# A change to a kernel

A Trainium2 kernel in raw Bass. Each change is traced through the code before it is run; then its result is given, and at the end why.

## The inputs

From the reference program:

~~~python
kernel_name = 'mk_pixart_resid_d2_seqx_r8_bb6ec2'
~~~

The reference program's inputs, by name, type and shape:

~~~text
x: float32 [32, 64, 128]
cond_1024: float32 [32, 128]
ctx_1024: float32 [32, 64, 128]
L0_xcond_W_attn: float32 [64, 256]
L0_xcond_b_attn: float32 [64]
L0_xcond_W_comb: float32 [128, 256]
L0_xcond_b_comb: float32 [128]
L0_xcond_W_ih: float32 [128, 128]
L0_xcond_b_ih: float32 [128]
L0_xcond_W_hh: float32 [128, 128]
L0_xcond_b_hh: float32 [128]
L0_xcond_W_out: float32 [128, 128]
L0_xcond_b_out: float32 [128]
L0_ffn_router_w: float32 [64, 128]
L0_ffn_e_bias: float32 [64]
L0_ffn_Wg: float32 [64, 128, 64]
L0_ffn_Wu: float32 [64, 128, 64]
L0_ffn_Wd: float32 [64, 64, 128]
L0_ffn_SWg: float32 [128, 128]
L0_ffn_SWu: float32 [128, 128]
L0_ffn_SWd: float32 [128, 128]
L1_xcond_attn1_wq: float32 [128, 1024]
L1_xcond_attn1_wk: float32 [128, 1024]
L1_xcond_attn1_wv: float32 [128, 1024]
L1_xcond_attn1_wo: float32 [1024, 128]
L1_xcond_attn1_bo: float32 [128]
L1_xcond_attn2_wq: float32 [128, 1024]
L1_xcond_attn2_wk: float32 [128, 1024]
L1_xcond_attn2_wv: float32 [128, 1024]
L1_xcond_attn2_wo: float32 [1024, 128]
L1_xcond_attn2_bo: float32 [128]
L1_xcond_ff_w1: float32 [128, 1024]
L1_xcond_ff_b1: float32 [1024]
L1_xcond_ff_w2: float32 [512, 128]
L1_xcond_ff_b2: float32 [128]
L1_xcond_norm1_w: float32 [128, 256]
L1_xcond_norm1_b: float32 [256]
L1_xcond_norm2_w: float32 [128, 256]
L1_xcond_norm2_b: float32 [256]
L1_xcond_norm3_w: float32 [128, 256]
L1_xcond_norm3_b: float32 [256]
L1_ffn_weight: float32 [128, 128]
L1_ffn_disha: float32 [64, 128]
~~~

## The kernel

This version passes the check below. Parts that the changes do not touch are left out, as marked.

~~~python
from contextlib import ExitStack
import concourse.bass as bass
from concourse import mybir
F32 = mybir.dt.float32
F16 = mybir.dt.float16
BF16 = mybir.dt.bfloat16
ALU = mybir.AluOpType
ACT = mybir.ActivationFunctionType
AX_X = mybir.AxisListType.X
P = 128
EPS = 1e-5
HALVES = ((0, 0), (0, 1), (1, 0))
SPLIT = 4097.0
WSCALE = 16.0
TAKEN = -3.0e38
IDLE_GAPS = 4
# ... lines 17 to 30 left out
    def settle(self, ins):
        self.mark(ins)
        self.engine.wait_ge(self.sem, self.base + self.n)
def build(nc, ins, out):
    B, T, D = ins["x"].shape
    L = ins["ctx_1024"].shape[1]
    E, _, I = ins["L0_ffn_Wg"].shape
    TL = P // B
    NT = T // TL
    CH = 4
    TPC = NT // CH
    SPC = T // CH
    CT = SPC * B
    PAIRS = E // 2
    NPAIR = B // 2
# ... lines 46 to 51 left out
    FC = ins["L1_xcond_ff_w2"].shape[0] // P
    assert D == P and L == 64 and I == 64 and CT == 512 and H == 16 and TPC == 4
    ctx = ExitStack()
    with ctx:
        def sb(name, shape, dt=F32):
            return ctx.enter_context(nc.sbuf_tensor(name, shape, dt))
        def sem(name):
            return ctx.enter_context(nc.semaphore(name))
        ident = sb("ident", [P, P])
        identb = sb("identb", [P, P], BF16)
        ones_row = sb("ones_row", [1, P])
        ebmask = sb("ebmask", [P, B])
# ... lines 64 to 71 left out
        raw_attn, raw_comb = w12[0:L, 0:2 * D], w12[:, 2 * D:4 * D]
        raw_ih, raw_hh, raw_out, raw_ffn = (w12[:, i * P:(i + 1) * P] for i in range(4, 8))
        raw_cond, raw_router = w12[0:B, 8 * P:9 * P], w12[0:E, 9 * P:10 * P]
        battn_row = sb("battn_row", [1, 2 * L])
        bout_row = sb("bout_row", [1, P])
        bcomb = sb("bcomb", [P, 1])
        b2col = sb("b2col", [P, 2])
        bh = sb("bh", [P, 1])
# ... lines 80 to 82 left out
        w_attnT = sb("w_attnT", [P, 2, 2 * L])
        w_T = sb("w_T", [P, 4, P])
        w_T2 = sb("w_T2", [P, 2 * P + B + E])
        w_outT, condT, w_routerT = w_T2[:, 0:P], w_T2[:, 2 * P:2 * P + B], w_T2[:, 2 * P + B:]
        ctxT = sb("ctxT", [P, B * L])
        encC = sb("encC", [P, 2, NPAIR, P], F16)
        wg = sb("wg", [P, PAIRS, 2, P], F16)
        wu = sb("wu", [P, PAIRS, 2, P], F16)
        wd = sb("wd", [P, PAIRS, P])
        swgu = sb("swgu", [P, 2, 2, P], F16)
        swd = sb("swd", [P, P])
# ... lines 94 to 100 left out
        ss = sb("ss", [P, 6, B])
        xtok = sb("xtok", [P, NT, P])
        xn = sb("xn", [P, NT, P])
        coef_rows = nc.dram_tensor("coef_rows", [CH, E, CT], F32).ap()
        coef_wide = xn[:, :, :].rearrange("p (d n) t -> p d (n t)", d=2)
        cen = sb("cen", [P, NT, P])
        xnT = sb("xnT", [P, NT * P])
# ... lines 108 to 114 stand in the diff
        wg_f, wu_f = (w[:, :, :, :].rearrange("p n x d -> p (n x d)").bitcast(F32) for w in (wg, wu))
        raw_qk = wu_f.rearrange("p (a n) -> p a n", a=4)
# ... lines 117 to 127 stand in the diff
        incl = sb("incl", [P, NT])
        excl = sb("excl", [P, NT])
        blocks = sb("blocks", [P, CT])
        xn2_next = blocks
        bsum = sb("bsum", [P, 2, TPC])
# ... lines 133 to 136 left out
        xn2_halves = xnT[:, :].bitcast(F16)
        def xn2_half(m, x):
            return xn2_halves[:, bass.ds(m * 2 * CT + x * CT, CT)]
# ... lines 140 to 157 left out
        thcb = sb("thcb", [P, 2, 2, CT])
        th = thcb[:, 0]
        ctx_tok = thcb[:, :, :, :].rearrange("p a b (n d) -> p (a b n) d", d=P)
        ga = ex[:, 2, :]
        gu = ex[:, 3:5, :]
        hid = ex[:, 5:7, :]
# ... lines 164 to 177 left out
                 "B": feed("B", wu_f, tiles(wg_f[:, 0:CT]), tiles(wg_f[:, CT:2 * CT]), wg_f[:, 2 * CT:3 * CT],
                           few[:, 9 * TPC:18 * TPC], (7, 1, 4))}
# ... lines 180 to 185 left out
        halves_of += [[wu[:, 4 * c:4 * c + 4, x, :] for x in range(2)] for c in range(8)]
        SHARED = 8
        WEIGHTS = len(halves_of)
        def landed(eng, c):
            eng.wait_ge(s[f"landed{c % SLOTS}"], 16 * (c // SLOTS + 1 + (c % SLOTS == SHARED % SLOTS and c >= SHARED)))
        def landing_view(c):
            return landing[:, c % SLOTS, 0:2 * P if c == SHARED else CT].rearrange("p (n d) -> p n d", d=P)
        enc_f = encC[:, :, :, :].rearrange("p x j d -> p (x j d)").bitcast(F32)
        QUADS = NPAIR // 4
        STAGES = ((0, 0), (1, 0), (0, 1), (2, 0), (1, 1), (3, 0), (2, 1), (3, 1))
# ... lines 196 to 205 left out
        a_PT = xnT[:, 0:1024].bitcast(F16).rearrange("p (x m y) -> p x m y", x=2, y=P)
# ... lines 207 to 217 left out
        def source(n):
            k, g, a, j = item(n)
            return (a_c[:, crossed(k) % 2] if a else a_h[:, k % 2])[:, :, j * P:(j + 1) * P]
        ps = ctx.enter_context(nc.psum_tensor("ps", [P, 8, 512], F32))
        s = {n: sem(n) for n in (
# ... lines 223 to 229 stand in the diff
            "pro_dve", "gu_ps", "th_ready", "gu_ready", "hid_ready", "y_ready", "x2_ready",
            "unit_dve",
            "wv_in", "wo_in",
            *(f"a_{y}" for y in (
                "x2T", "x2", "xin", "stats", "rstd", "nrm", "nT", "hm", "h32", "h_hi", "h_lo", "c_hi", "c_lo",
                "G", "G_hi", "G_lo", "S", "max", "sub", "exp", "sum", "P", "PT", "PT_hi", "PT_lo",
                "Z", "Z_hi", "Z_copy", "Z_lo", "O", "OT", "W", "res", "dve", "pool")),
            "f_up", "f_gelu", "f_hid", "f_dve", "f_pool", "f_out",
            *(f"f_{x}_{y}" for x in "AB" for y in ("stats", "rstd", "norm", "nT", "hT", "down", "nT2", "n2", "last")))}
        def apart(eng):
# ... lines 240 to 250 stand in the diff
        groups.append(("rnn_w_in", [(0, tr(raw_attn[:, 0:D])), (L, tr(raw_attn[:, 0:D])),
                                    (2 * L, tr(raw_attn[:, D:])), (3 * L, tr(raw_attn[:, D:]))],
                       w_attnT[:, :, :].rearrange("p a b -> p (a b)"), None))
        groups.append(("rnn_w_in", [(0, tr(raw_comb[:, 0:D])), (P, tr(raw_comb[:, D:])), (2 * P, tr(raw_ih[:, :])),
                                    (3 * P, tr(raw_hh[:, :]))], w_T[:, :, :].rearrange("p a b -> p (a b)"), None))
        groups.append(("rnn_w_in", [(0, tr(raw_out[:, :])), (P, tr(raw_ffn[:, :])), (2 * P, tr(raw_cond[:, :])),
                                    (2 * P + B, tr(raw_router[:, :]))], w_T2[:, :], None))
# ... lines 258 to 260 left out
        for g in range(4):
            groups.append(("none", [(i * P, ("m", ctxT[:, (4 * g + i) * P:(4 * g + i + 1) * P], w_T[:, 1, :]))
                                    for i in range(4)],
                           tuple(encC[:, x, 4 * g:4 * g + 4, :] for x in range(2)), 3 + g))
        for g in range(4):
            groups.append(("xn_ready", [(i * P, tr(xn[:, 4 * g + i, :])) for i in range(4)],
                           xnT[:, g * 512:(g + 1) * 512], None))
# ... lines 268 to 281 left out
        groups.append(("norm_in", [(j * B, ("m", norm_w[:, j // 2, (j % 2) * P:(j % 2 + 1) * P], condT))
# ... lines 283 to 296 left out
        def splits(g):
            return isinstance(groups[g][2], tuple)
# ... lines 299 to 301 left out
        def evacuated(eng, g):
            eng.wait_ge(s[setup_sem[g]], setup_count[g])
        def all_evacuated(eng, g):
            for name in ("setup_dve", "setup_act"):
                if name in setup_sem[:g + 1]:
                    eng.wait_ge(s[name], setup_sem[:g + 1].count(name))
        def setup_bank(g):
            return bank(g % 8 if g < N_RNN else (g - N_RNN) % 4)
        late_gaps = [*range(0, 33, 2), *(gap for gap in range(34, 50) if gap % IDLE_GAPS)]
        LATE = {gap: N_RNN + i for i, gap in enumerate(late_gaps)}
        assert len(LATE) == N_SETUP - N_RNN
        LATE_OUT = {gap + (gap % 4 == 0): g for gap, g in LATE.items()}
# ... lines 314 to 325 left out
        def evac(eng, copy, g):
            dst = groups[g][2]
            eng.wait_ge(s["setup_ps"], g + 1)
            copy(dst, setup_bank(g)[:, 0:width(groups[g][1])]).then_inc(s[setup_sem[g]], 1)
        GAPS = IDLE_GAPS * SPC
        STOPS = {40: 0, 44: 1, 48: 2, 52: 3, 56: "sum", 57: "count", 58: "keep", 60: "scales"}
        PRO = {0: "project", 1: "residual", 2: "stats", 5: "norm", 6: "x1T", 7: "xn2T", 9: "router",
# ... lines 333 to 352 stand in the diff
            return range(GAPS if m is not None or tail is None else END_GAP - GAPS + 1)
        block = ctx.enter_context(nc.Block())
        @block.sync
        def _(sp):
            xv = ins["x"].rearrange("b (n t) d -> t b n d", t=TL)
            for tl in range(TL):
                sp.dma_start(xtok[tl * B:(tl + 1) * B, :, :], xv[tl]).then_inc(s["x_in"], 16)
            for a in range(2):
                sp.dma_start(ctx_tok[a * L:(a + 1) * L, :, :],
                             ins["ctx_1024"].rearrange("(j a) l d -> a l j d", a=2)[a]).then_inc(s["ctx_in"], 16)
            for a in range(2):
                for j, w in enumerate(("wq", "wk")):
                    sp.dma_start(raw_qk[:, 2 * a + j, :], ins[f"L1_xcond_attn{a + 1}_{w}"]).then_inc(s["qk_in"], 16)
            for a in range(2):
                sp.dma_start(wv32[:, a, :], ins[f"L1_xcond_attn{a + 1}_wv"]).then_inc(s["wv_in"], 16)
            sp.dma_start(swd[:, :], ins["L0_ffn_SWd"]).then_inc(s["moe_w_in"], 16)
# ... lines 369 to 387 left out
            for a in range(2):
                sp.dma_start(wd[a * I:(a + 1) * I, :, :],
# ... lines 390 to 397 left out
            def coef_pass(m):
                sp.wait_ge(s["coefT_ready"], m + 1)
                rows = coef_rows[bass.ds(m, 1), :, :].rearrange("o e t -> (o e) t")
                sp.dma_start(rows, coefT).then_inc(s["coef_stored"], 16)
                sp.wait_ge(s["coef_stored"], 16 * (m + 1))
                for d in range(PAIRS // 2):
                    if d >= 2:
                        sp.wait_ge(s["hid_ready"], m * UNITS + 2 * d - 2)
                    elif not first(m):
                        sp.wait_ge(s["hid_ready"], m * UNITS - 3 + 2 * d)
# ... lines 408 to 412 left out
            sp.wait_ge(s["exact_ready"], CH * 17)
# ... lines 414 to 418 left out
            with sp.Fori(0, CH) as j:
                sp.wait_ge(s["f_out"], j + 1)
                sp.dma_start(outv[:, bass.ts(j, TPC), :], x2tok[:, bass.ts(j, TPC), :]).then_inc(s["out_stored"], 16)
            sp.wait_ge(s["out_stored"], 16 * CH)
# ... lines 423 to 427 left out
        def _(pool):
            chain = [0]
            def settle(ins_):
                chain[0] += 1
                ins_.then_inc(s["pool_chain"], 1)
                pool.wait_ge(s["pool_chain"], chain[0])
# ... lines 434 to 460 left out
            nc.gpsimd.memset(ones_row[:, :], 1.0).then_inc(s["consts_ready"], 2)
# ... lines 462 to 464 left out
            def pool_chunk(k, c):
                c0 = c * TPC
                def tok(t):
                    return t[:, bass.ds(c0, TPC), :]
                def col(v):
                    return v[:, bass.ds(c0, TPC)].unsqueeze(2).broadcast_to([P, TPC, P])
# ... lines 471 to 473 left out
                add, sub, mul = ALU.add, ALU.subtract, ALU.mult
                for o, a, b, op in ((t, q, split_b, mul), (u, t, q, sub), (qh, t, u, sub), (ql, q, qh, sub),
                                    (p, q, col(den), mul), (t, qh, col(den_hi), mul), (t, t, p, sub),
                                    (w, qh, col(den_lo), mul), (t, t, w, add), (w, ql, col(den_hi), mul),
                                    (t, t, w, add), (w, ql, col(den_lo), mul), (t, t, w, add),
                                    (e, tok(cen), p, sub), (e, e, t, sub), (e, e, col(rden), mul)):
# ... lines 480 to 484 left out
            with pool.Fori(0, CH) as c:
# ... lines 486 to 488 left out
            def unit(m, n):
                done = m * UNITS + n
                pool.wait_ge(s["gu_ready"], done + 1)
                if n < PAIRS:
                    pool.wait_ge(s[f"coef_in{n // 2 % 2}"], 32 * (m * (PAIRS // 4) + n // 4 + 1))
                if others(m, n) is not None:
# ... lines 495 to 501 stand in the diff
                    if m is not None and PRO.get(gap) == "stats":
                        t = Tally(pool, s["rstd_ready"], 2)
                        t.round(m)
                        pool.wait_ge(s["stats_ready"], m + 1)
                        t.settle(nc.gpsimd.tensor_tensor(rstd[:, :], mv[:, :, 1], k_eps.broadcast_to([P, TPC]), ALU.add))
                        t.mark(nc.gpsimd.tensor_tensor(rstd[:, :], rstd[:, :], k_rsqrt.broadcast_to([P, TPC]), ALU.pow))
                    for chunk, n in units_at(gap, m, tail, 1):
                        unit(chunk, n)
            stages(pool, stage)
            pool.wait_ge(s["x2_ready"], CH)
# ... lines 512 to 516 left out
            def prep_rstd(k):
                g, a = STAGES[k]
                add, mul, pow_ = ALU.add, ALU.mult, ALU.pow
# ... lines 520 to 544 left out
            def normalise(n, u):
                pool.wait_ge(s["a_sum"], 2 * n + u + 1)
                half = a_P[:, 4 * u:4 * u + 4]
                nc.gpsimd.tensor_tensor(half, half, a_sum[:, u, :].rearrange("p (m b) -> p m b", b=2).unsqueeze(3)
                                        .broadcast_to([P, 4, 2, 64]), ALU.mult).then_inc(s["a_P"], 1)
# ... lines 550 to 556 left out
            for n in range(ITEMS):
                k, g, a, j = item(n)
                ahead = k + 1 < len(STAGES)
# ... lines 560 to 578 left out
        def _(act):
# ... lines 580 to 583 left out
            for t in range(2):
                act.dma_start(battn_row[:, t * L:(t + 1) * L], ins["L0_xcond_b_attn"].unsqueeze(0)).then_inc(s["rnn_w_in"], 16)
            act.dma_start(bout_row[:, :], ins["L0_xcond_b_out"].unsqueeze(0)).then_inc(s["rnn_w_in"], 16)
            act.dma_start(bcomb[:, :], ins["L0_xcond_b_comb"].unsqueeze(1)).then_inc(s["rnn_w_in"], 16)
# ... lines 588 to 598 left out
            copy = nc.scalar.copy
            def setup(g):
                evac(act, copy, g)
            for g in range(N_RNN):
                if setup_sem[g] == "setup_act":
                    setup(g)
# ... lines 605 to 621 stand in the diff
                    all_evacuated(act, N_SETUP - 1)
                    nc.scalar.copy(xT[:, :, bass.ds(m * SPC, SPC)].rearrange("p b t -> p t b"),
                                   bank(7).rearrange("p (t b) -> p t b", b=B)).then_inc(s["x1T_ready"], 1)
                elif p == "router":
                    act.wait_ge(s["router_ps"], m + 1)
                    nc.scalar.activation(ez[:, :, :], bank(7)[:, 0:TPC * E].rearrange("p (n e) -> p n e", e=E),
                                         ACT.Exp, scale=-1.0).then_inc(s["ez_ready"], 1)
            def unit(m, n):
                if n == 0:
                    act.wait_ge(s["coefT_ps"], m + 1)
                    if not first(m):
                        act.wait_ge(s["coef_stored"], 16 * m)
                    nc.scalar.copy(coefT, bank(7)[0:E, :]).then_inc(s["coefT_ready"], 1)
                done = m * UNITS + n
# ... lines 636 to 646 stand in the diff
                        if place == 0:
                            rnn_exp(k, st)
                        elif place == 3:
                            rnn_tanh(k, st)
                    if first(k) and gap in SPLITS:
                        c = SPLITS[gap]
                        landed(act, c)
                        nc.scalar.activation(halves_of[c][0], landing_view(c), ACT.Copy, scale=WSCALE)\
                          .then_inc(s["weights_hi"], 1)
                    if first(k) and gap in LATE_OUT and setup_sem[LATE_OUT[gap]] == "setup_act":
                        setup(LATE_OUT[gap])
                    if m is not None and gap in PRO:
                        part(m, PRO[gap])
                    for chunk, n in units_at(gap, m, tail):
                        unit(chunk, n)
            evacuated(act, 2)
            nc.scalar.copy(Hc[:, SPC - 1, :], condT).then_inc(s["h_ready"], 1)
            all_evacuated(act, N_RNN - 1)
            stages(act, stage)
            act.wait_ge(s["x2_ready"], CH)
            def prep_x2(k):
                g = STAGES[k][0]
                act.wait_ge(s["a_x2T"], g + 1)
                nc.scalar.copy(x2tok[:, 4 * g:4 * g + 4, :], bank(6 if k < 2 else 7).rearrange("p (j d) -> p j d", d=P))\
                  .then_inc(s["a_x2"], 1)
            def prep_h_hi(k):
                act.wait_ge(s["a_h32"], k + 1)
                nc.scalar.copy(a_h[:, k % 2, 0], a_h32).then_inc(s["a_h_hi"], 1)
            def prep_c_hi(k):
# ... lines 676 to 679 left out
                nc.scalar.copy(a_c[:, i % 2, 0], ctxT[:, 4 * g * P:4 * (g + 1) * P]).then_inc(s["a_c_hi"], 1)
# ... lines 681 to 704 left out
            def exps(n, u):
# ... lines 706 to 708 left out
                nc.scalar.activation(a_P[:, 4 * u:4 * u + 4], bank(4 + u).rearrange("p (m b k) -> p m b k", b=2, k=64),
                                     ACT.Exp, scale=1.0 / DH ** 0.5).then_inc(s["a_exp"], 1)
# ... lines 711 to 741 left out
            with act.Fori(0, CH // 2) as j:
                for u in range(2 * FC):
                    x, c = "AB"[u // FC], u % FC
                    act.wait_ge(s["f_up"], (j * 2 * FC + u) * 2 + 2)
                    nc.scalar.activation(feeds[x]["th"][:, c, :], bank(up_banks(u)[1]), ACT.Gelu,
                                         bias=b1c[:, FC + c:FC + c + 1]).then_inc(s["f_gelu"], 1)
                for x in "AB":
                    act.wait_ge(s[f"f_{x}_nT2"], j + 1)
                    nc.scalar.copy(feeds[x]["xnT"], bank(feeds[x]["norm_bank"])).then_inc(s[f"f_{x}_n2"], 1)
        @block.vector
        def _(dve):
            V = nc.vector
            chain = [0]
            def settle(ins_):
                chain[0] += 1
                ins_.then_inc(s["dve_setup"], 1)
                dve.wait_ge(s["dve_setup"], chain[0])
            add, sub, mul = ALU.add, ALU.subtract, ALU.mult
            dve.wait_ge(s["x_in"], 16 * TL)
# ... lines 761 to 786 left out
            def split(hi, lo, a, t, u):
                settle(V.tensor_scalar(t, a, SPLIT, None, mul))
                settle(V.tensor_tensor(u, t, a, sub))
                settle(V.tensor_tensor(hi, t, u, sub))
                settle(V.tensor_tensor(lo, a, hi, sub))
# ... lines 792 to 794 left out
            settle(V.tensor_tensor(f[3], f[3], f[2], sub))
# ... lines 796 to 800 left out
            settle(V.tensor_tensor(f[5], var, f[2], sub))
            settle(V.tensor_tensor(f[5], f[5], f[3], sub))
            settle(V.reciprocal(f[6], den))
# ... lines 804 to 807 left out
            settle(V.reciprocal(rden, den))
# ... lines 809 to 816 left out
            settle(V.tensor_tensor(bh[:, :], b2col[:, 0:1], b2col[:, 1:2], add))
# ... lines 818 to 820 left out
            dve.wait_ge(s["norm_in"], 16 * 8)
            evacuated(dve, 2)
            settle(V.tensor_tensor(w_eff[:, :], w_T2[:, P:2 * P], dd[:, :], add))
            rt = Tally(dve, s["rnn_dve"], SPC)
# ... lines 825 to 850 stand in the diff
                    dve.wait_ge(s["exact_ready"], (p + 1) * 17)
                    settle(V.tensor_tensor_scan(blocks[:, :], blockmask[:, :],
                                                cen[:, :, :].rearrange("p n d -> p (n d)")[:, p * CT:(p + 1) * CT],
                                                0.0, mul, add))
                    b4 = blocks[:, :].rearrange("p (n k x) -> p n k x", k=4, x=32)[:, :, :, 31]
# ... lines 856 to 859 left out
                elif p == "sum":
                    settle(V.tensor_tensor_scan(incl[:, :], blockmask[:, 1:1 + NT], flags[:, :], 0.0, mul, add))
                    V.tensor_tensor(excl[:, :], incl[:, :], flags[:, :], sub).then_inc(s["flags_ready"], 1)
# ... lines 863 to 870 left out
            def part(m, p):
                if p == "residual":
                    dve.wait_ge(s["wout_ps"], m + 1)
                    dve.wait_ge(s["exact_ready"], CH * 17)
                    for t in range(TPC):
                        pt.mark(V.scalar_tensor_tensor(x1c[:, t, :], bank(7)[:, t * P:(t + 1) * P], keep[:, bass.ds(m * TPC + t, 1)],
                                                       xtok[:, bass.ds(m * TPC + t, 1), :].rearrange("p n d -> p (n d)"),
# ... lines 878 to 897 left out
                elif p == "router":
# ... lines 899 to 901 left out
                    V.tensor_tensor(xn2_half(m, 1), xn2_next[:, :], xn2_half(m, 0), sub).then_inc(s["xn2T_ready"], 1)
                elif isinstance(p, tuple):
                    route(m, p[1])
            def route(m, i):
# ... lines 906 to 933 left out
                elif i == 8:
                    pt.settle(V.tensor_reduce(grank[:, :, :], ga_, AX_X, add))
# ... lines 936 to 949 left out
                elif i == 10:
# ... lines 951 to 953 left out
                    pt.settle(V.tensor_reduce(csum[:, :], coef[:, :, :], AX_X, add))
                    pt.settle(V.tensor_scalar(csum[:, :], csum[:, :], 1e-20, None, add))
                    pt.settle(V.reciprocal(csum[:, :], csum[:, :]))
                else:
                    pt.settle(V.tensor_scalar(csum[:, :], csum[:, :], 2.5 * 0.5 / WSCALE ** 2, None, mul))
# ... lines 959 to 975 stand in the diff
                dve.wait_ge(s["x1T_ready"], m + 1)
                V.tensor_tensor(dst, dst, bank(5).rearrange("p (t b) -> p t b", b=B), add)\
                 .then_inc(s["x2_ready"], 1)
            def stage(k, m, tail, recur):
                if recur:
                    rt.round(k)
                if m is not None:
                    pt.round(m)
                for gap in gaps_of(m, tail):
# ... lines 985 to 990 stand in the diff
                        V.scalar_tensor_tensor(halves_of[c][1], landing_view(c), WSCALE, halves_of[c][0], mul, sub)\
                         .then_inc(s["weights_lo"], 1)
                    if first(k) and gap in LATE_OUT and setup_sem[LATE_OUT[gap]] == "setup_dve":
                        setup(LATE_OUT[gap])
                    if first(k) and gap in STOPS:
                        stops(STOPS[gap])
                    if m is not None and gap in PRO:
                        part(m, PRO[gap])
# ... lines 999 to 1005 stand in the diff
            def a_mark(ins_):
                a_chain[0] += 1
                ins_.then_inc(s["a_dve"], 1)
            def a_settled():
# ... lines 1010 to 1027 left out
            def prep_norm(k):
# ... lines 1029 to 1032 left out
                for j in range(4):
                    last = V.tensor_scalar(a_nrm[:, j, :], (a2tok if a else x2tok)[:, 4 * g + j, :], a_mv[:, j, 0:1],
                                           a_rs[:, 2, j:j + 1], sub, mul)
# ... lines 1036 to 1038 left out
            def prep_h32(k, part):
                g, a = STAGES[k]
                scale, shift = (ss[:, 2 * a + i, 8 * g:8 * g + 8].unsqueeze(2).broadcast_to([P, 8, 64]) for i in range(2))
                h8 = a_h32.rearrange("p (b t) -> p b t", t=64)
                dve.wait_ge(s["a_nT"], k + 1)
                if part == 0:
                    V.tensor_tensor(h8, bank(7).rearrange("p (b t) -> p b t", t=64), scale, mul).then_inc(s["a_hm"], 1)
# ... lines 1046 to 1048 left out
            def prep_h_low(k):
                dve.wait_ge(s["a_h_hi"], k + 1)
                V.tensor_tensor(a_h[:, k % 2, 1], a_h32, a_h[:, k % 2, 0], sub).then_inc(s["a_h_lo"], 1)
            def residual(k):
# ... lines 1053 to 1056 left out
                rows = a2tok[:, 4 * g:4 * g + 4, :]
                V.tensor_tensor(rows, bank(7).rearrange("p (j d) -> p j d", d=P), rows, add).then_inc(s["a_res"], 1)
            def G_low(n, b):
                dve.wait_ge(s["a_G_hi"], 4 * n + b + 1)
                lo, hi = (a_Gs[n % 2][:, x, :, 4 * b:4 * b + 4, :].rearrange("p b h q -> p h b q") for x in (1, 0))
                V.tensor_tensor(lo, bank(b).rearrange("p (h b q) -> p h b q", h=4, b=2), hi, sub).then_inc(s["a_G_lo"], 1)
            def PT_low(n, u):
                dve.wait_ge(s["a_PT_hi"], 2 * n + u + 1)
                lo, hi = (a_PT[:, x, 4 * u:4 * u + 4, :] for x in (1, 0))
                V.tensor_tensor(lo, bank(6 + u).rearrange("p (m y) -> p m y", y=P), hi, sub).then_inc(s["a_PT_lo"], 1)
# ... lines 1067 to 1070 left out
            def sums(n, u):
# ... lines 1072 to 1076 left out
                V.reciprocal(a_sum[:, u, :], a_sum[:, u, :]).then_inc(s["a_sum"], 1)
# ... lines 1078 to 1089 left out
            for n in range(-1, ITEMS + 1):
                k, j = divmod(n, 4)
                ahead = 0 <= k < len(STAGES) - 1
# ... lines 1093 to 1125 left out
            with dve.Fori(0, CH // 2) as j:
# ... lines 1127 to 1144 left out
                def chunk(x):
# ... lines 1146 to 1152 left out
                for x in "AB":
# ... lines 1154 to 1156 left out
                    scale, shift = (ss[:, n, bass.ds(chunk(x) * 8, 8)].unsqueeze(2).broadcast_to([P, 8, T]) for n in (4, 5))
# ... lines 1158 to 1165 left out
                    V.scalar_tensor_tensor(t["hid"][:, c, :], bank(up_banks(u)[0]), b1c[:, c:c + 1], t["th"][:, c, :],
                                           add, mul).then_inc(s["f_hid"], 1)
# ... lines 1168 to 1173 left out
                for x in "AB":
                    t = feeds[x]
                    dve.wait_ge(s[f"f_{x}_last"], j + 1)
                    V.tensor_tensor(x2tok[:, bass.ds(chunk(x) * TPC, TPC), :], t["x3"], tiles(bank(t["last_bank"])), add)\
# ... lines 1178 to 1181 left out
        def _(pe):
            mm = nc.tensor.matmul
            need = {"rnn_w_in": 16 * RNN_DMAS, "ctx_in": 32, "xn_ready": 1, "qk_in": 64, "wv_in": 32, "wo_in": 32,
                    "norm_in": 16 * 8}
            def setup(g):
# ... lines 1187 to 1189 left out
                if after is not None:
# ... lines 1191 to 1195 left out
                for n, (col, item) in enumerate(items):
                    if item[0] == "t":
                        in_ = item[1]
                        k = in_.shape[0]
                        last = nc.tensor.transpose(setup_bank(g)[:, col:col + k], in_, ident[0:k, 0:k])
                    else:
                        last = mm(setup_bank(g)[:, col:col + item[2].shape[-1]], item[1], item[2], start=True, stop=True)
                last.then_inc(s["setup_ps"], 1)
            pe.wait_ge(s["ident_ready"], 1)
            for g in range(N_RNN):
# ... lines 1206 to 1254 stand in the diff
                    if not first(m):
                        pe.wait_ge(s["coefT_ready"], m)
                    for t in range(TPC):
                        hs = Hc[:, t * TL:(t + 1) * TL, :].rearrange("p t b -> p (t b)")
                        mm(bank(7)[:, t * P:(t + 1) * P], hs, w_outT, start=True, stop=False)
                        last = mm(bank(7)[:, t * P:(t + 1) * P], ones_row[:, :], bout_row[:, :], start=False, stop=True)
                    last.then_inc(s["wout_ps"], 1)
                elif p in ("x1T", "xn2T"):
# ... lines 1263 to 1266 left out
                    for t in range(TPC):
                        last = nc.tensor.transpose(bank(7)[:, t * P:(t + 1) * P],
                                                   (x1c if p == "x1T" else xn2c)[:, t, :], ident[:, :])
                    last.then_inc(s["tr_ready"], 1)
                elif p == "router":
                    pe.wait_ge(s["xn2_next_ready"], m + 1)
                    for t in range(TPC):
                        last = mm(bank(7)[:, t * E:(t + 1) * E], xn2_next[:, t * P:(t + 1) * P], w_routerT,
                                  start=True, stop=True)
                    last.then_inc(s["router_ps"], 1)
                elif p == "coefT":
                    pe.wait_ge(s["coef_ready"], m + 1)
                    for t in range(TPC):
                        last = mm(bank(7)[0:E, t * P:(t + 1) * P], left[:, t, :], ident[:, :], start=True, stop=True)
                    last.then_inc(s["coefT_ps"], 1)
            def unit(m, n):
                if n == 0:
                    pe.wait_ge(s["xn2T_ready"], 2 * m + 2)
                    pe.wait_ge(s["weights_lo"], WEIGHTS)
# ... lines 1286 to 1292 stand in the diff
                last.then_inc(s["gu_ps"], 1)
            def down(m, n):
# ... lines 1295 to 1301 stand in the diff
                    st, place = divmod(gap, IDLE_GAPS)
                    if recur:
                        rnn(k, st, place)
                    if first(k) and gap in LATE:
                        setup(LATE[gap])
                    if first(k) and STOPS.get(gap) == "count":
                        pe.wait_ge(s["flags_ready"], 1)
                        mm(bank(3)[:, 0:NT], upto[:, :], flags[:, :], start=True, stop=False)
                        mm(bank(3)[:, 0:NT], same[:, :], excl[:, :], start=False, stop=True).then_inc(s["cnt_ready"], 1)
                    if m is not None and gap in PRO:
                        part(m, PRO[gap])
                    for chunk, n in units_at(gap, m, tail, 5):
                        down(chunk, n)
                    for chunk, n in units_at(gap, m, tail):
                        unit(chunk, n)
            stages(pe, stage)
            pe.wait_ge(s["att_w_in"], 16 * ATT_DMAS)
            pe.wait_ge(s["x2_ready"], CH)
            def prep_x2T(k):
                g, b = STAGES[k][0], 6 if k < 2 else 7
                for j in range(4):
                    last = nc.tensor.transpose(bank(b)[:, j * P:(j + 1) * P],
                                               xT[:, 8 * g + 2 * j:8 * g + 2 * j + 2, :].rearrange("p b t -> p (b t)"), ident[:, :])
                last.then_inc(s["a_x2T"], 1)
            def prep_nT(k):
                pe.wait_ge(s["a_nrm"], k + 1)
                for j in range(4):
                    last = nc.tensor.transpose(bank(7)[:, j * P:(j + 1) * P], a_nrm[:, j, :], ident[:, :])
                last.then_inc(s["a_nT"], 1)
            def back(k):
                for j in range(4):
                    last = nc.tensor.transpose(bank(7)[:, j * P:(j + 1) * P], a_OT[:, k % 2, j * P:(j + 1) * P], ident[:, :])
# ... lines 1334 to 1345 left out
            def S(n, u):
# ... lines 1347 to 1351 left out
                for m_ in range(4):
                    hp = 4 * u + m_
                    for b in range(2):
                        for i, (x, v) in enumerate(HALVES):
                            c = (2 * m_ + b) * 64
                            m = mm(bank(4 + u)[:, c:c + 64], a_Gs[n % 2][:, x, b, 2 * hp:2 * hp + 2, :].rearrange("p h q -> p (h q)"),
                                   src[:, v, b * 64:(b + 1) * 64], start=(m_ == 0 and b == 0 and i == 0), stop=False,
                                   skip_group_check=True)
                m.then_inc(s["a_S"], 1)
            def less_max(n, u):
                pe.wait_ge(s["a_max"], 2 * n + u + 1)
                mm(bank(4 + u).rearrange("p (c k) -> p c k", k=64), identb[:, :],
                   a_max[:, u, :].unsqueeze(2).broadcast_to([P, HP, 64]), start=False, stop=True,
                   skip_group_check=True).then_inc(s["a_sub"], 1)
# ... lines 1366 to 1496 left out
~~~

## The check

Each version is built for the chip and then run in the instruction-level simulator with its race detector on. The run must end, and the outputs must be finite and agree with the reference within bounds. A version can fail by a data race, a semaphore race, a deadlock, NaN or inf, wrong values, a read of memory that it has not written, or a refusal by the build. The simulator fills memory that was never written with NaN and refuses most reads of bytes that still belong to an earlier tile.

## Change 1, to the kernel above

~~~diff
--- before.py
+++ after.py
@@ -108,7 +108,6 @@
         xT = sb("xT", [P, B, T])
         wv32 = xT[:, :, :].rearrange("p (a b) t -> p a (b t)", a=2)
         Hc = sb("Hc", [P, SPC, B])
-        xnc = sb("xnc", [P, CT])
         small = sb("small", [P, 24, NT])
         (mean, var, den, rden, den_hi, den_lo) = (small[:, i, :] for i in range(6))
         ex = sb("ex", [P, 7, CT])
@@ -117,11 +116,11 @@
         raw_o = wu_f[:, 0:2 * HP * P].rearrange("p (a i n) -> p a i n", a=2, i=HP)
         wvT = wu_f[:, 2 * HP * P:4 * HP * P].rearrange("p (a i n) -> p a i n", a=2, i=HP)
         big = wd[:, :, :].rearrange("p (a b) d -> p a b d", a=4)
-        e_sb = sb("e_sb", [B, 2 * L])
-        nmax = sb("nmax", [B, 1])
-        esum = sb("esum", [B, 1])
-        rsum = sb("rsum", [B, 1])
-        diag = sb("diag", [B, B])
+        e_sb = sb("e_sb", [P, 2 * L])
+        nmax = sb("nmax", [P, 1])
+        esum = sb("esum", [P, 1])
+        rsum = sb("rsum", [P, 1])
+        diag = sb("diag", [P, B])
         eb = sb("eb", [P, 2, B], F16)
         comb = sb("comb", [P, B])
         flags = sb("flags", [P, NT])
@@ -223,7 +222,7 @@
             "ident_ready", "consts_ready", "waited_apart", "coef_stored", "coef_in0", "coef_in1", "x_in", "rnn_w_in", "ctx_in", "moe_w_in", "weights_hi", "weights_lo",
             *(f"landed{i}" for i in range(4)), "att_w_in", "qk_in", "norm_in", "out_stored",
             "setup_ps", "setup_dve", "setup_act", "split_hi", "dve_setup", "den0_ready", "den_ready", "xn_ready", "pool_chain", "exact_ready",
-            "xnc_ready", "logits_ready", "nmax_ready", "exp_ready", "diag_ready", "eT_ready", "eb_hi", "eb_lo",
+            "logits_ready", "nmax_ready", "exp_ready", "diag_ready", "eT_ready", "eb_hi", "eb_lo",
             "comb_ps_ready", "comb_ready", "hn_ready", "h_ready", "rnn_dve",
             "wout_ps", "flags_ready", "cnt_ready", "stats_ready", "rstd_ready", "norm_ready", "tr_ready",
             "x1T_ready", "xn2_next_ready", "xn2T_ready", "router_ps", "ez_ready", "coef_ready", "coefT_ps", "coefT_ready",
@@ -240,11 +239,13 @@
             eng.sem_inc(s["waited_apart"], 1)
         def bank(i):
             return ps[:, i, :]
-        def step_banks(k):
-            return (7, 6, 5, 4) if first(k) else (6, 6, 6, 6)
+        X_BANK, Y_BANK = 6, 4
         def first(k):
             return isinstance(k, int) and k == 0
-        COMB, ET, HN = (slice(2 * L + i * B, 2 * L + (i + 1) * B) for i in range(3))
+        ET, HN = slice(0, B), slice(B, 2 * B)
+        LOGITS = slice(TL * B, TL * B + 2 * L)
+        def rows(st):
+            return slice(st % TL * B, (st % TL + 1) * B)
         groups = []
         def tr(in_):
             return ("t", in_)
@@ -333,20 +334,21 @@
                **{gap: ("route", i) for i, gap in enumerate(g for g in range(10, 26) if g % IDLE_GAPS)}, 26: "coefT"}
         UNITS = PAIRS + 1
         U0 = 28
-        unit_gap = [U0 + 2 * min(n, PAIRS - 1) for n in range(UNITS)]
+        unit_gap = [U0 + 2 * n - (n == PAIRS) for n in range(UNITS)]
         END_GAP = unit_gap[-1] + 6
         def units_at(gap, m, tail, delay=0):
             return [(chunk, n) for chunk, g in ((tail, gap + GAPS), (m, gap)) if chunk is not None
                     for n in range(UNITS) if unit_gap[n] + delay == g]
         def others(m, n):
-            if isinstance(m, int) and m == 0 and n < 2:
-                return None
-            return m * UNITS + n - (1 if n else 0)
+            done = m * UNITS + n
+            return done - 1 if done >= 2 else None
+        def side(m, n):
+            return (m * UNITS + n) % 2
         def stages(eng, stage):
             stage(0, None, None, True)
             stage(1, 0, None, True)
-            with eng.Fori(0, CH - 2) as j:
-                stage(j + 2, j + 1, j, True)
+            for k in range(2, CH):
+                stage(k, k - 1, k - 2, True)
             stage(CH, CH - 1, CH - 2, False)
             stage(CH + 1, None, CH - 1, False)
         def gaps_of(m, tail):
@@ -495,7 +497,7 @@
                     pool.wait_ge(s["y_ready"], others(m, n))
                 wide = coef_wide[:, n // 2 % 2, n % 2 * CT:(n % 2 + 1) * CT]
                 other = wide if n < PAIRS else k_shared.broadcast_to([P, CT])
-                nc.gpsimd.tensor_tensor(hid[:, n % 2, :], gu[:, n % 2, :], other, ALU.mult)\
+                nc.gpsimd.tensor_tensor(hid[:, side(m, n), :], gu[:, side(m, n), :], other, ALU.mult)\
                   .then_inc(s["hid_ready"], 1)
             def stage(k, m, tail, recur):
                 for gap in gaps_of(m, tail):
@@ -605,17 +607,14 @@
             def rnn_exp(k, st):
                 t = k * SPC + st
                 act.wait_ge(s["nmax_ready"], t + 1)
-                nc.scalar.activation(e_sb[:, :], bank(step_banks(k)[0])[0:B, 0:2 * L], ACT.Exp, bias=nmax[:, :],
-                                     accum_out=esum[:, :]).then_inc(s["exp_ready"], 1)
+                r = rows(st)
+                nc.scalar.activation(e_sb[r, :], bank(X_BANK)[r, LOGITS], ACT.Exp, bias=nmax[r, :],
+                                     accum_out=esum[r, :]).then_inc(s["exp_ready"], 1)
             def rnn_tanh(k, st):
                 t = k * SPC + st
                 act.wait_ge(s["hn_ready"], t + 1)
-                nc.scalar.activation(Hc[:, st, :], bank(step_banks(k)[3])[:, HN], ACT.Tanh, bias=bh[:, :])\
+                nc.scalar.activation(Hc[:, st, :], bank(Y_BANK)[:, HN], ACT.Tanh, bias=bh[:, :])\
                   .then_inc(s["h_ready"], 1)
-            def xn_chunk(k):
-                if not first(k):
-                    act.wait_ge(s["hn_ready"], k * SPC)
-                nc.scalar.copy(xnc[:, :], xnT[:, bass.ds(k * CT, CT)]).then_inc(s["xnc_ready"], 1)
             def part(m, p):
                 if p == "x1T":
                     act.wait_ge(s["tr_ready"], 2 * m + 1)
@@ -636,11 +635,9 @@
                 act.wait_ge(s["gu_ps"], done + 1)
                 if others(m, n) is not None:
                     act.wait_ge(s["gu_ready"], others(m, n))
-                nc.scalar.activation(th[:, n % 2, :], bank(n % 2), ACT.Tanh, scale=0.5 / WSCALE)\
+                nc.scalar.activation(th[:, side(m, n), :], bank(side(m, n)), ACT.Tanh, scale=0.5 / WSCALE)\
                   .then_inc(s["th_ready"], 1)
             def stage(k, m, tail, recur):
-                if recur:
-                    xn_chunk(k)
                 for gap in gaps_of(m, tail):
                     st, place = divmod(gap, IDLE_GAPS)
                     if recur:
@@ -825,26 +822,26 @@
             pt = Tally(dve, s["pro_dve"], 74)
             def rnn(k, st, place):
                 t = k * SPC + st
-                logits_bank, comb_bank, eT_bank, _ = (bank(i) for i in step_banks(k))
+                x_bank, eT, r = bank(X_BANK), bank(Y_BANK)[:, ET], rows(st)
                 if place == 0:
                     dve.wait_ge(s["logits_ready"], t + 1)
-                    V.tensor_reduce(nmax[:, :], logits_bank[0:B, 0:L], AX_X, ALU.max, negate=True)\
+                    V.tensor_reduce(nmax[r, :], x_bank[r, LOGITS.start:LOGITS.start + L], AX_X, ALU.max, negate=True)\
                      .then_inc(s["nmax_ready"], 1)
                 elif place == 1:
                     dve.wait_ge(s["exp_ready"], t + 1)
-                    rt.settle(V.reciprocal(rsum[:, :], esum[:, :]))
-                    V.tensor_scalar(diag[:, :], ident[0:B, 0:B], rsum[:, :], 2.0, mul, mul)\
+                    rt.settle(V.reciprocal(rsum[r, :], esum[r, :]))
+                    V.tensor_scalar(diag[r, :], ident[r, r], rsum[r, :], 2.0, mul, mul)\
                      .then_inc(s["diag_ready"], 1)
                     dve.wait_ge(s["eT_ready"], t + 1)
-                    V.tensor_tensor(eb[:, 0, :], eT_bank[:, ET], ebmask[:, :], mul).then_inc(s["eb_hi"], 1)
+                    V.tensor_tensor(eb[:, 0, :], eT, ebmask[:, :], mul).then_inc(s["eb_hi"], 1)
                     dve.wait_ge(s["eb_hi"], t + 1)
                     for a in range(2):
-                        r = slice(a * L, (a + 1) * L)
-                        V.tensor_tensor(eb[r, 1, a::2], eT_bank[r, ET][:, a::2], eb[r, 0, a::2], sub)\
+                        half = slice(a * L, (a + 1) * L)
+                        V.tensor_tensor(eb[half, 1, a::2], eT[half, a::2], eb[half, 0, a::2], sub)\
                          .then_inc(s["eb_lo"], 1)
                 elif place == 2:
                     dve.wait_ge(s["comb_ps_ready"], t + 1)
-                    V.tensor_scalar(comb[:, :], comb_bank[:, COMB], bcomb[:, :], 0.0, add, ALU.max)\
+                    V.tensor_scalar(comb[:, :], x_bank[:, rows(st)], bcomb[:, :], 0.0, add, ALU.max)\
                      .then_inc(s["comb_ready"], 1)
             def stops(p):
                 if isinstance(p, int):
@@ -959,17 +956,19 @@
                     V.tensor_tensor(coef_pairs, coef[:, :, :].rearrange("p t (n a) -> p t n a", a=2),
                                     csum[:, :].unsqueeze(2).unsqueeze(3).broadcast_to([P, TPC, PAIRS, 2]), mul)\
                      .then_inc(s["coef_ready"], 1)
-            def unit(m, n):
+            def gated(m, n):
                 done = m * UNITS + n
                 dve.wait_ge(s["th_ready"], done + 1)
-                if others(m, n) is not None or n == 1:
+                if done:
                     dve.wait_ge(s["gu_ready"], done)
-                V.scalar_tensor_tensor(ga[:, :], th[:, n % 2, :], 1.0, bank(n % 2), add, mul)\
+                V.scalar_tensor_tensor(ga[:, :], th[:, side(m, n), :], 1.0, bank(side(m, n)), add, mul)\
                  .then_inc(s["unit_dve"], 1)
+            def product(m, n):
+                done = m * UNITS + n
                 dve.wait_ge(s["unit_dve"], done + 1)
                 if others(m, n) is not None:
                     dve.wait_ge(s["hid_ready"], others(m, n))
-                V.tensor_tensor(gu[:, n % 2, :], ga[:, :], bank(2 + n % 2), mul).then_inc(s["gu_ready"], 1)
+                V.tensor_tensor(gu[:, side(m, n), :], ga[:, :], bank(2 + side(m, n)), mul).then_inc(s["gu_ready"], 1)
             def add_units(m):
                 dve.wait_ge(s["y_ready"], (m + 1) * UNITS)
                 dst = xT[:, :, bass.ds(m * SPC, SPC)].rearrange("p b t -> p t b")
@@ -985,6 +984,8 @@
                     st, place = divmod(gap, IDLE_GAPS)
                     if recur:
                         rnn(k, st, place)
+                    for chunk, n in units_at(gap, m, tail, 2):
+                        product(chunk, n)
                     if first(k) and gap in SPLITS:
                         c = SPLITS[gap]
                         dve.wait_ge(s["weights_hi"], c + 1)
@@ -999,7 +1000,7 @@
                     if tail is not None and gap + GAPS == END_GAP:
                         add_units(tail)
                     for chunk, n in units_at(gap, m, tail, 1):
-                        unit(chunk, n)
+                        gated(chunk, n)
             stages(dve, stage)
             dve.wait_ge(s["att_w_in"], 16 * ATT_DMAS)
             a_chain = [0]
@@ -1206,49 +1207,41 @@
                 setup(g)
             all_evacuated(pe, N_RNN - 1)
             pe.wait_ge(s["consts_ready"], 2)
+            def x_parts(t):
+                xs, x_bank = xnT[:, t * B:(t + TL) * B], bank(X_BANK)
+                mm(x_bank[:, 0:TL * B], w_T[:, 0, :], xs, start=True, stop=False, skip_group_check=True)
+                mm(x_bank[:, LOGITS], xs, w_attnT[:, 0, :], start=False, stop=False, skip_group_check=True)
+                mm(x_bank[:, LOGITS], ones_row[:, :], battn_row[:, :], start=False, stop=False, skip_group_check=True)
             def rnn(chunk, st, place):
                 t = chunk * SPC + st
                 h_prev = Hc[:, (st - 1) % SPC, :]
-                xs = xnc[:, st * B:(st + 1) * B]
-                lb, cb, tb, hb = (bank(i) for i in step_banks(chunk))
-                logits, comb_ps, eT, hn = lb[0:B, 0:2 * L], cb[:, COMB], tb[:, ET], hb[:, HN]
-                ahead = first(chunk)
-                def logits_of_x(st):
-                    mm(logits, xnc[:, st * B:(st + 1) * B], w_attnT[:, 0, :], start=True, stop=False)
-                    mm(logits, ones_row[0:1, 0:B], battn_row[:, :], start=False, stop=False)
+                x_bank, r = bank(X_BANK), rows(st)
+                logits, comb_ps = x_bank[r, LOGITS], x_bank[:, r]
+                eT, hn = bank(Y_BANK)[:, ET], bank(Y_BANK)[:, HN]
                 if place == 0:
-                    if st == 0:
-                        pe.wait_ge(s["xnc_ready"], chunk + 1)
-                        if ahead:
-                            logits_of_x(st)
+                    if t == 0:
+                        x_parts(0)
                     pe.wait_ge(s["h_ready"], t + 1)
-                    if not ahead:
-                        logits_of_x(st)
-                    mm(logits, h_prev, w_attnT[:, 1, :], start=False, stop=True).then_inc(s["logits_ready"], 1)
+                    mm(logits, h_prev, w_attnT[:, 1, :], start=False, stop=True, skip_group_check=True)\
+                        .then_inc(s["logits_ready"], 1)
                 elif place == 1:
                     pe.wait_ge(s["diag_ready"], t + 1)
-                    mm(eT, e_sb[:, :], diag[:, :], start=True, stop=True).then_inc(s["eT_ready"], 1)
+                    mm(eT, e_sb[r, :], diag[r, :], start=True, stop=True).then_inc(s["eT_ready"], 1)
                 elif place == 2:
-                    if not ahead:
-                        pe.wait_ge(s["eb_lo"], 2 * t + 2)
-                    mm(comb_ps, w_T[:, 0, :], xs, start=True, stop=False)
                     pe.wait_ge(s["eb_hi"], t + 1)
                     for u, v in ((0, 0), (1, 0), (0, 1)):
                         if v == 1:
                             pe.wait_ge(s["eb_lo"], 2 * t + 2)
                         for j in range(NPAIR):
                             last = mm(comb_ps[:, 2 * j:2 * j + 2], encC[:, u, j, :], eb[:, v, 2 * j:2 * j + 2],
-                                      start=False, stop=(v == 1 and j == NPAIR - 1))
+                                      start=False, stop=(v == 1 and j == NPAIR - 1), skip_group_check=True)
                     last.then_inc(s["comb_ps_ready"], 1)
-                    if ahead:
-                        mm(hn, w_T[:, 3, :], h_prev, start=True, stop=False)
+                    mm(hn, w_T[:, 3, :], h_prev, start=True, stop=False)
                 else:
                     pe.wait_ge(s["comb_ready"], t + 1)
-                    if not ahead:
-                        mm(hn, w_T[:, 3, :], h_prev, start=True, stop=False)
                     mm(hn, w_T[:, 2, :], comb[:, :], start=False, stop=True).then_inc(s["hn_ready"], 1)
-                    if ahead and st < SPC - 1:
-                        logits_of_x(st + 1)
+                    if st % TL == TL - 1 and t < T - 1:
+                        x_parts(t + 1)
             def part(m, p):
                 if p == "project":
                     pe.wait_ge(s["h_ready"], (m + 1) * SPC + 1)
@@ -1286,7 +1279,7 @@
                     pe.wait_ge(s["moe_w_in"], 16 * MOE_DMAS)
                 if others(m, n) is not None:
                     pe.wait_ge(s["gu_ready"], others(m, n))
-                for w, bk in ((wg, n % 2), (wu, 2 + n % 2)):
+                for w, bk in ((wg, side(m, n)), (wu, 2 + side(m, n))):
                     of = w[:, n] if n < PAIRS else swgu[:, bk // 2]
                     for i, (u, v) in enumerate(HALVES):
                         last = mm(bank(bk), of[:, u, :], xn2_half(m, v), start=(i == 0), stop=(i == 2))
@@ -1295,7 +1288,7 @@
                 if n == 0 and not first(m):
                     pe.wait_ge(s["x2_ready"], m)
                 pe.wait_ge(s["hid_ready"], m * UNITS + n + 1)
-                mm(bank(5), wd[:, n, :] if n < PAIRS else swd[:, :], hid[:, n % 2, :],
+                mm(bank(5), wd[:, n, :] if n < PAIRS else swd[:, :], hid[:, side(m, n), :],
                    start=(n == 0), stop=(n == UNITS - 1)).then_inc(s["y_ready"], 1)
             def stage(k, m, tail, recur):
                 for gap in gaps_of(m, tail):
~~~

### Trace

**Step 1. Hunks in order.**
- Line 108: `xnc` is removed (2 KiB per partition).
- Line 117: `e_sb`, `nmax`, `esum`, `rsum` and `diag` grow from B to P partitions.
- Line 223: `xnc_ready` is removed.
- Line 240: `step_banks` becomes `X_BANK` 6 and `Y_BANK` 4. `ET`, `HN`, `LOGITS` and `rows(st)` are redefined.
- Line 333: `unit_gap`, `others`, the new `side`, and `stages` unrolled in Python.
- Line 495: Pool's `hid` and `gu` are indexed by `side`.
- - Line 605: ACT's exp uses row slices, its tanh reads `Y_BANK`, `xn_chunk` is gone, and `th` uses `side`.
- Line 825: the DVE rnn uses row slices.
- Lines 959 to 999: the DVE unit splits into `gated` (delay 1) and `product` (delay 2).
- Line 1206: the PE adds `x_parts`, run once per TL steps.
- Lines 1286 and 1295: the PE unit and `down` use `side`.

**Step 2. Numbers.** `STAGES` has four groups of eight batches, so B=32. Then TL=4, SPC=16, T=64, NT=16 and GAPS=64. `wu[:, 4 * c:4 * c + 4` for c to 7 gives PAIRS=32 and UNITS=33, which is odd, so parity by `n` alone would repeat across a chunk boundary. `LOGITS` is columns 128:256. `rows(st)` is 0:32, 32:64, 64:96 or 96:128.

**Step 3. Space and names.** Per-partition widths are unchanged and 2 KiB is freed. The printed users of `xnc`, `xnc_ready`, `COMB` and `step_banks` are all rewritten. Local `rows =` in `coef_pass` and `residual` shadows only inside those functions. Left-out lines could hold another use; none is printed.

**Step 4. Does `x_parts` accumulate correctly?** At t=0 the first mm, `start=True` over columns 0:128 of all partitions, clears bank 6's bits in four quadrants and sets those columns. The second writes `LOGITS` with bits clear, so it overwrites. The `ones_row[:, :]` mm then adds `battn_row` to all 128 rows. Row index is (t%4)*32+b, matching `xs = xnT[:, t * B:(t + TL) * B]`. At step t the h term adds to `x_bank[r, LOGITS]`, and comb adds to `x_bank[:, r]` over all partitions, where the bits are set. No `start=True` reaches bank 6 until the next `x_parts`. The Trainium skill's PSUM page gives exactly this whole-bank, per-quadrant clearing. At t=3 `x_parts(4)` runs after `comb_ready`, the middle trip t=31 does `x_parts(32)`, and t=63 skips. The sums hold.

**Step 5. Could bank 6 collide?** PE writes logits; DVE reads for `nmax`; ACT reads after `nmax_ready`; DVE issues `diag` after `exp_ready`; PE waits `diag_ready` and writes comb only after `eb_hi`. DVE reads comb after `comb_ps_ready`, and meanwhile PE writes only bank 4. `x_parts` follows `pe.wait_ge(s["comb_ready"], t + 1)`. Every access is in one chain.

**Step 6. Bank 4.** `eT` (`start=True`) at step t follows `h_ready` t+1, so the old `hn` has been read. `hn`'s first mm follows the wait for `eb_lo` 2t+2, so DVE has finished reading `eT`. Its clear removes no live sum, and the second `hn` mm accumulates on set bits. Late setup uses `(g - N_RNN) % 4`, banks 0 to 3; counts use 3, `down` uses 5 and parts use 7. The earlier setup in banks 4 and 6 is closed by `all_evacuated(pe, N_RNN - 1)`.

**Step 7. Are the row-sliced operands legal?** `e_sb[r, :]` and `diag[r, :]` start on the same partition, 0, 32, 64 or 96, with K=32. The logits output has M=32 at those starts. The Trainium skill's TensorE page allows these four starts. `ident[r, r]` is a 32×32 identity sharing `rsum[r, :]`'s quadrant. Consecutive `eT` matmuls on different row tiles are separated by a whole recurrence step. The old partition-0 writers are all moved: `nmax`, `esum`, `rsum`, `diag` and `e_sb` are each written in row r before being read there.

**Step 8. `xnT` is now read live, and `xn2_halves` aliases it. Is a chunk overwritten early?** `xn2_half(m, x)` covers f32 columns m*512 to (m+1)*512. It is written in stage m+1, after the transposes. The last `x_parts` on chunk m is at st=11 of stage m; at st=15 the read is already of chunk m+1. PE completes matmuls in order, and `tr_ready` comes from a later PE instruction. Writing chunk m thus follows its reads. The setup side rests on the `xnT` groups being below N_RNN; the defining line is left out, but `after` value `3 + g` places groups 11 to 14 there, and the former ACT copy of later chunks had no further evacuation wait either, so nothing printed contradicts it.

**Step 9. Unit buffers across the chunk boundary.** done = 33m+n, and sides alternate by done. PE unit d waits `gu_ready` ≥ d-1, so `product(d-2)`, the last reader of bank 2 + side, is complete, and so is `gated(d-2)` before it, the last reader of bank side. ACT's `th` has the same wait. `product(d)` waits `hid_ready` ≥ d-1 before reusing `gu`. Pool waits `y_ready` ≥ d-1 before reusing `hid`. For d=33 (m=1, n=0), side is 1 and d=32 is side 0, so there is no clash. `coef_wide` stays indexed by n, matching `coef_pass`: its wait 33m-3 for d=0 covers units 28 and 29.

**Step 10. `ga` is single. Can `gated(d+1)` come before `product(d)`?** Gaps are 28, 30, ..., 90, 91, then 92 (next chunk's 28). `product(31)` is at tail gap 28 and `gated(32)` is also at 28; the loop places `product` first. `product(32)` and `gated(33)` share gap 29, with the same order. `dve.wait_ge(s["gu_ready"], done)` is thus already issued for, and `unit_dve` orders the read of `ga`.

**Step 11. Deadlock at the bunched gaps.** PE unit 33 at gap 28 needs `product(31)` on DVE gap 28, which follows DVE's `nmax`; that needs PE's logits of gap 28, issued before the unit. ACT does exp before its unit there. `product(33)` at gap 30 needs `hid(31)`, which needs `down(29)` at gap 27; `product(36)` at gap 36 needs `down(32)` at gap 32. All are behind. Pool's stats at gap 2 needs DVE stats there; Pool's preceding unit needs the product at DVE gap 2, which precedes the part. No cycle appears.

**Step 12. The tail.** END_GAP = 91+6 = 97, so `add_units` is at tail gap 33 and the last `down` at gap 32. `down(m+1, 0)` at PE gap 33 waits `x2_ready`; DVE's rnn at gap 33 needs `eT`, which PE issues before that `down`. The final stage has 34 gaps, 0 to 33, and includes it.

**Step 13. Unrolled stages.** k = 2, 3 give (2,1,0) and (3,2,1), the same sequence as the loop. Integer m was already used in stages 1 and 4. The tallies keep one settle per step for `rt`; `pt` is untouched.

**Step 14. Forecast.** No fault was found. The riskiest new access is PE's direct read of `xnT`, closed by PE order ahead of `tr_ready`; the next is the four-step group in bank 6, closed by the `comb_ready` wait before `x_parts`. Left-out names and the builder's handling of operands starting at partition 96 remain as small risks. A pass is expected.

Verdict before the run: it passes the check (chance of passing: 83 in 100).

### Result

The version passed the check. It also gave the right result on a Trainium2 chip.

## Why change 1 passed

A near version deadlocked:

~~~text
DeadlockException: Deadlock detected!
simulate(): machine quiescent with 43 timeline(s) still parked — deadlock:
  core 0 I-10186: parked on SemWait { wait: SyncWait { sync_type: semaphore, id: 160, ant_name: Some("gu_ready"), wait_mode: sem_ge_imm, wait_value: Some(33), wait_reg: None }, receive_overhead_ns: 29 }
  core 0 I-193
~~~

From that version to this one (the hunks that bear on the fault; 4 others are left out):

~~~diff
--- before.py
+++ after.py
@@ -341,7 +341,8 @@
                     for n in range(UNITS) if unit_gap[n] + delay == g]
         def others(m, n):
-            if isinstance(m, int) and m == 0 and n < 2:
-                return None
-            return m * UNITS + n - (1 if n else 0)
+            done = m * UNITS + n
+            return done - 1 if done >= 2 else None
+        def side(m, n):
+            return (m * UNITS + n) % 2
         def stages(eng, stage):
             stage(0, None, None, True)
@@ -968,5 +969,5 @@
                 if others(m, n) is not None:
                     dve.wait_ge(s["hid_ready"], others(m, n))
-                V.tensor_tensor(gu[:, n % 2, :], ga[:, :], bank(2 + n % 2), mul).then_inc(s["gu_ready"], 1)
+                V.tensor_tensor(gu[:, side(m, n), :], ga[:, :], bank(2 + side(m, n)), mul).then_inc(s["gu_ready"], 1)
             def add_units(m):
                 dve.wait_ge(s["y_ready"], (m + 1) * UNITS)
@@ -1279,5 +1280,5 @@
                 if others(m, n) is not None:
                     pe.wait_ge(s["gu_ready"], others(m, n))
-                for w, bk in ((wg, n % 2), (wu, 2 + n % 2)):
+                for w, bk in ((wg, side(m, n)), (wu, 2 + side(m, n))):
                     of = w[:, n] if n < PAIRS else swgu[:, bk // 2]
                     for i, (u, v) in enumerate(HALVES):
~~~

The place most easily broken is the chunk boundary. `unit_gap` puts unit 32 at gap 91, so its `product` falls at 93, which is gap 29 of the next stage. Unit 33 (m=1, n=0) is issued by PE at gap 28.

The near version's `others(1, 0)` gave 1*33 + 0 = 33, so that PE unit waited for `gu_ready` 33, meaning product 32. DVE reaches it only after `rnn` at gap 29, whose place 1 does `dve.wait_ge(s["eT_ready"], t + 1)`. PE issues that `eT` matmul at gap 29, behind the parked unit: a cycle. The message prints `gu_ready` with `wait_value: Some(33)`; it names no engine, so I-10186 is likely that PE wait.

Here `return done - 1 if done >= 2 else None` gives 32, met by product 31 at gap 28. DVE issues it after `nmax`, which needs only logits that PE issued before the unit.

The looser wait needs different buffers for neighbours. Under `n % 2`, units 32 and 33 both use side 0. `side(m, n)` gives 0 and 1, so unit 33 writes banks 1 and 3 while product 32 may still read bank 2. These rules come from the code's own order and counts.

The trace in hindsight. Steps 9 to 11 decided it: wait `gu_ready` ≥ d-1, sides 0 and 1 for units 32 and 33, and product 31 at gap 28 before unit 33. Recounted, these hold, as do END_GAP 97, down 29 at gap 27 and down 32 at gap 32. No step's conclusion is false; step 5's "PE writes only bank 4" holds for the recurrence alone, since PE units at place 2 also write banks 0 to 3, none of them bank 6.

Step 8 rested on a left-out line for the `xnT` groups lying below `N_RNN`. Step 3 rested on left-out lines holding no other `xnc`. The pass settles both for this kernel, along with the doubt about operands starting at partition 96; the chip's right result was reported separately. The trace did not work through a wait of 33 at the boundary; the near run supplies that.

To carry over. When a unit's work is split over later gaps of in-order queues, recount each cross-engine wait at the chunk boundary, and check that the producer is not issued behind something the waiter must issue later. With an odd unit count, check buffer parity on the running index too.
